# A change to a kernel

A Trainium2 kernel in raw Bass. Each change is traced through the code before it is run; then its result is given, and at the end why.

## The inputs

From the reference program:

~~~python
kernel_name = 'mk_prb_d2_jaxref_r4_d24a75'
~~~

The reference program's inputs, by name, type and shape:

~~~text
L0_attn_x: float32 [2, 2048, 256]
L0_attn_Wq: float32 [256, 256]
L0_attn_bq: float32 [256]
L0_attn_Wk: float32 [256, 256]
L0_attn_bk: float32 [256]
L0_attn_Wv: float32 [256, 256]
L0_attn_bv: float32 [256]
L0_attn_gamma: float32 [256]
L0_attn_beta: float32 [256]
L0_ffn_Wr: float32 [256, 8]
L0_ffn_br: float32 [8]
L0_ffn_W1: float32 [8, 256, 256]
L0_ffn_b1: float32 [8, 256]
L0_ffn_W2: float32 [8, 256, 256]
L0_ffn_b2: float32 [8, 256]
L1_attn_w_qkv: float32 [256, 768]
L1_attn_w_proj: float32 [256, 256]
L1_ffn_router_weight: float32 [16, 256]
L1_ffn_e_bias: float32 [16]
L1_ffn_gate_w: float32 [16, 128, 256]
L1_ffn_up_w: float32 [16, 128, 256]
L1_ffn_down_w: float32 [16, 256, 128]
L1_ffn_sh_gate_w: float32 [256, 256]
L1_ffn_sh_up_w: float32 [256, 256]
L1_ffn_sh_down_w: float32 [256, 256]
~~~

## The kernel

This version passes the check below. Parts that the changes do not touch are left out, as marked.

~~~python
from contextlib import ExitStack
import concourse.bass as bass
from concourse import mybir
P = 128
ALU = mybir.AluOpType
ACT = mybir.ActivationFunctionType
AX = mybir.AxisListType
F32 = mybir.dt.float32
BF16 = mybir.dt.bfloat16
I32 = mybir.dt.int32
U32 = mybir.dt.uint32
class Steps:
# ... lines 13 to 35 left out
def staggered(eng, count, depth, stages, turn=2):
    def edge(steps):
        for i in steps:
# ... lines 39 to 47 left out
def row_sums(nc, lanes, parts):
    tt = nc.vector.tensor_tensor
    each = list(enumerate(parts))
# ... lines 51 to 67 left out
def square_sums(nc, lanes, parts):
    tt = nc.vector.tensor_tensor
    each = [(l, acc, sq.rearrange("p t (w i) -> p t w i", w=8), out) for l, (acc, sq, out) in enumerate(parts)]
# ... lines 71 to 123 left out
def norm_and_project(nc, x_dram, xn_dram, mask_dram, kbias_dram, w, shared, load_ahead, qs_dram, ks_dram, vs_dram, ffn_dram, B, T, C, HEADS,
# ... lines 125 to 129 left out
    TT = 4
    CH = TT * P
    NT = B * T // P
    HT = NT // B
    N = B * T // CH
    NB = N // B
    D = C // HEADS
    E = w["Wr"].shape[1]
    SLOTS = 2
    NQ = vs_dram.shape[0] // B
    HQ = HEADS // NQ
# ... lines 141 to 151 left out
    SUM, NM, VAR, ROOT, REC, NSH, NSL, ZS, MASK = range(9)
# ... lines 153 to 199 left out
    with nc.Block() as block:
        @block.sync
        def _(sp):
# ... lines 203 to 219 left out
            def store(c):
# ... lines 221 to 235 left out
                for q in range(NQ):
                    sp.dma_start(vs_dram[b * NQ + q][:, u * TT:(u + 1) * TT],
# ... lines 238 to 255 left out
            sp.wait_ge(va_out, 16 * NQ * N)
# ... lines 257 to 261 left out
        def _(pool):
# ... lines 263 to 279 left out
            for c in range(N):
                for t0 in AFTER_VALUES.get(c, ()):
                    low(t0)
                last_part(c)
                for t0 in AFTER_OUTPUT.get(c, ()):
# ... lines 285 to 359 left out
        def _(act):
# ... lines 361 to 396 left out
            def take_values(c):
                if c == 0:
                    act.wait_ge(va_set, 1)
                wait(act, va_out, c * (16 * NQ))
# ... lines 401 to 413 left out
            for c in range(N):
                take(c)
                for t0 in AFTER_VALUES.get(c, ()):
# ... lines 417 to 423 left out
                for t0 in AFTER_OUTPUT.get(c, ()):
                    quotient(t0)
        @block.vector
        def _(dve):
# ... lines 428 to 503 left out
                        b2h[:, b:b + 1, :].to_broadcast([P, 2, C]), ALU.mult, ALU.add).then_inc(fo_ok, 1)
            means(0)
            means(1)
            squares(0)
            variances(0)
            roots(0)
            quotient(0)
            quotient(2)
            quotient(4)
            dve.wait_ge(w_in, 16 * 9)
            ts(bqs[:], bq[:], 0.25, None, ALU.mult).then_inc(consts_ok, 1)
            choose(0)
            quotient(6)
            for c in range(N):
                if c == NB:
                    choose(1)
                split(c)
                biased(c)
                for t0 in AFTER_VALUES.get(c, ()):
                    quotient(t0)
                if c == 0:
                    squares(1)
                elif c == 1:
                    variances(1)
                elif c == 2:
                    roots(1)
                elif c == N - 2:
                    zero_sums(0)
                elif c == N - 1:
                    zero_sums(1)
                    ts(st[:, MASK, :], st[:, ZS, :], 0.0, None, ALU.not_equal).then_inc(mask_ok, 1)
                output(c)
                for t0 in AFTER_OUTPUT.get(c, ()):
                    quotient(t0)
            dve.wait_ge(turned, 1)
            ts(kb[:], pg[0:NT, 0:P], -1.0, 2.0 ** 32, ALU.add, ALU.mult).then_inc(kb_ok, 1)
def attention(nc, qs_dram, ks_dram, vs_dram, kbias_dram, mask_dram, att_dram, slots_dram, x_dram, xn_dram, ffn_dram, gamma, x1_dram,
              ahead_a, ahead_r, B, T, C, HEADS, HV, ctx):
    sb = lambda name, shape, dt=F32: ctx.enter_context(nc.sbuf_tensor(name, shape, dt))
    ps = lambda name, shape, dt=F32: ctx.enter_context(nc.psum_tensor(name, shape, dt))
    sem = lambda name: nc.alloc_semaphore(name=name)
    D = C // HEADS
    HQ = 4
    NQ = B * HEADS // HQ
    QB = 512
    NB = T // QB
    KT = T // P
    RT, RC = P // 2, P // 2 - 3 * D
    NEG = -2.0 ** 32
    BF16_ONES = 0x3F803F80
    W1 = 512
    NS = 3
    first = []
    for qt in range(KT):
        for hh in range(0, HQ, 2):
            for i, k0 in enumerate(range(0, (qt + 1) * P, W1)):
                first.append((hh, qt, k0, min(W1, (qt + 1) * P - k0), i))
    groups = []
    for qb in range(NB):
        d = 4 * qb
        for kt in range(d):
            groups.append((qb, [(kt, 0, 512, 0)]))
        groups.append((qb, [(d, 0, 512, 0)]))
        groups.append((qb, [(d + 1, 128, 384, 0), (d + 3, 384, 128, 384)]))
        groups.append((qb, [(d + 2, 256, 256, 0)]))
    NG, N1 = len(groups), len(first)
    ends = [i for i, f in enumerate(first) if f[2] + f[3] == (f[1] + 1) * P]
    last = [max(g for g in range(NG) if groups[g][0] == qb) for qb in range(NB)]
    LAG, NP = 2, 3
    assert NG % NP == 0
    cost1 = [f[3] + 64 for f in first]
    width = [sum(p[2] for p in g[1]) + 64 for g in groups]
    done_at = [max(i for i, f in enumerate(first) if f[1] // 4 == qb) for qb in range(NB)]
    def lead(s):
        return min(0.52, 0.21 + 0.6 * s)
    def plan():
        steps, done, spent, passed, chain_, waiting = [], 0, 0.0, 0.0, [], []
        def chain_step():
            if chain_:
                k, m, qb = chain_.pop(0)
# ... lines 584 to 592 stand in the diff
                done += 1
                chain_step()
                chain_step()
# ... lines 596 to 606 stand in the diff
                if done == NQ * N1:
                    chain_step()
                if n < NQ:
# ... lines 610 to 615 stand in the diff
                    steps.append(("take", vn, last.index(vg), 0))
            if j >= LAG + 1:
                tn, tg = divmod(j - LAG - 1, NG)
                if tg in last:
                    steps.append(("turn", tn, last.index(tg), 0))
        assert done == NQ * N1 and not waiting and not chain_
        return steps
    steps = plan()
    uses = [(kind, n * {"first": N1, "rows": NB, "turn": NB}[kind] + a + 1)
            for kind, n, a, hh in steps if kind in ("first", "rows", "turn")]
    qa = sb("c_qa", [P, 2, HQ, T], BF16)
    ka = sb("c_ka", [P, 2, HQ, T], BF16)
    vh = sb("c_vh", [P, 2, KT, HQ, HV])
    prob = sb("c_prob", [P, NP, HQ, QB])
    osb = sb("c_osb", [P, QB])
    idf = sb("c_idf", [P, P])
    idb = sb("c_idb", [P, P], BF16)
    negk = sb("c_negk", [P, P], BF16)
    cut = sb("c_cut", [P, W1])
    spare = sb("c_spare", [P, 2, W1])
    mx = sb("c_mx", [P, HQ, KT, T // W1])
    nm = sb("c_nm", [P, HQ, KT])
    nr = sb("c_nr", [P, HQ, KT])
    msp = sb("c_msp", [P, HQ, 3, 4], BF16)
    mT = sb("c_mT", [12 * HQ, P], BF16)
    maskq = sb("c_maskq", [P, NQ, KT])
    rec = sb("c_rec", [P, 4, HQ])
    att = sb("c_att", [P, 2, KT, HQ * D])
    G = sb("c_gamma", [P, C])
    TT, NCH, NQB = 4, KT // 4, NQ // B
    part = sb("c_part", [P, NQB, TT, C // NQB])
    ff = sb("c_ff", [P, TT, C])
    stats = sb("c_stats", [P, KT, 6])
    mean, diff, var, root, one, scale = (sb(f"c_{n}", [P, KT]) for n in ("mean", "diff", "var", "root", "one", "scale"))
    g_in, part_in, ahead_in, sum_ok = sem("c_g_in"), sem("c_part_in"), sem("c_ahead_in"), sem("c_sum_ok")
    ahead_chain, x1_ok, x1_out = sem("c_ahead_chain"), sem("c_x1_ok"), sem("c_x1_out")
    A_, R_ = (a.rearrange("p c t e -> p (c t) e") for a in (ahead_a, ahead_r))
    pf = ps("c_pf", [P, 2, 2, W1])
    pst = ps("c_pst", [P, NS, QB])
    po = ps("c_po", [P, QB])
    main_in = [[sem(f"c_main_in{i}_{h}") for h in range(HQ)] for i in range(2)]
    rest_in = [sem(f"c_rest_in{i}") for i in range(2)]
    v_in = [sem(f"c_v_in{i}") for i in range(2)]
    mask_in = sem("c_mask_in")
    const_p = sem("c_const_p")
    main_ok, rest_ok = ([sem(f"c_{n}_ok{i}") for i in range(2)] for n in ("main", "rest"))
    ones_ok, mx_ok = sem("c_ones_ok"), sem("c_mx_ok")
    score_ok = sem("c_score_ok")
    exp_ok = sem("c_exp_ok")
    values_ok = sem("c_values_ok")
    first_ok = sem("c_first_ok")
    max_ok = sem("c_max_ok")
    split_ok = sem("c_split_ok")
    mturn_ok = sem("c_mturn_ok")
    mtake_ok = sem("c_mtake_ok")
    rows_in = sem("c_rows_in")
    take_ok = sem("c_take_ok")
    turn_ok = sem("c_turn_ok")
    att_ok = sem("c_att_ok")
    chain = sem("c_chain")
    chain2 = sem("c_chain2")
    att_out = [sem(f"c_att_out{i}") for i in range(2)]
    spare_ok = sem("c_spare_ok")
    NZ, XW = 24, slots_dram.shape[1]
    NSLOT = slots_dram.shape[0] // P
    TOP_K = 4
    zero = sb("c_zero", [P, NZ, XW])
    zero_ok, filled = sem("c_zero_ok"), sem("c_filled")
    main_at = [RT * (hh % 2) for hh in range(HQ)]
    rest_at = [RT - r for r in main_at]
    EVEN, ODD = slice(0, HQ, 2), slice(1, HQ, 2)
    words = lambda a, r0, s, heads: a[r0:r0 + RC, s, heads, :].bitcast(U32)
    with nc.Block() as block:
        @block.sync
        def _(sp):
            def load(m, s):
                of = lambda a, f, hh: a[f][(m * HQ + hh) * 3 * D:(m * HQ + hh + 1) * 3 * D]
                for hh in range(HQ):
                    r = slice(main_at[hh] + RC, main_at[hh] + RT)
                    sp.dma_start(qa[r, s, hh, :], of(qs_dram, 0, hh)).then_inc(main_in[s][hh], 16)
# ... lines 696 to 715 left out
            for n in range(NQ):
                b = n * HQ // HEADS
                sp.dma_start(maskq[:, n], mask_dram[:, b * KT:(b + 1) * KT]).then_inc(mask_in, 16)
            for kind, n, a, hh in steps:
                if kind == "rows":
# ... lines 721 to 723 left out
                elif kind == "values" and a == NG - 1 and n + 2 < NQ:
                    sp.wait_ge(values_ok, (n + 1) * NG)
                    load(n + 2, n % 2)
            for c in range(NCH):
                sp.wait_ge(x1_ok, c + 1)
                sp.dma_start(x1_dram.rearrange("(n p) c -> p n c", p=P)[:, c * TT:(c + 1) * TT, :], ahead_r[:, c]).then_inc(x1_out, 16)
            sp.wait_ge(x1_out, 16 * NCH)
        @block.gpsimd
        def _(pool):
# ... lines 733 to 776 left out
            for n in range(NQ):
# ... lines 778 to 782 left out
                if n == NQ - 3:
                    for i in range(2):
                        pool.wait_ge(att_out[i], 16 * NQB // 2)
                    for c in range(NCH):
                        sum_ahead(c)
            for i in range(2):
                pool.wait_ge(att_out[i], 16 * NQ // 2)
            pool.wait_ge(filled, 16 * (NSLOT // NZ))
        @block.tensor
        def _(pe):
            pe.wait_ge(const_p, 2)
            used = 0
            def free_slot():
                nonlocal used
                if used >= 2:
                    kind, count = uses[used - 2]
                    if kind == "first":
                        pe.wait_ge(max_ok, count)
                    elif kind == "rows":
# ... lines 802 to 806 left out
            for kind, n, a, hh in steps:
                s = n % 2
                if kind == "first":
# ... lines 810 to 819 left out
                elif kind == "rows":
# ... lines 821 to 824 left out
                elif kind == "score":
# ... lines 826 to 840 left out
                elif kind == "values":
# ... lines 842 to 854 left out
                elif kind == "turn":
# ... lines 856 to 859 left out
                    mm.then_inc(turn_ok, 1)
        @block.scalar
        def _(act):
            for kind, n, g, hh in steps:
                if kind != "score":
                    continue
                u = (n * NG + g) * HQ + hh
                w = sum(p[2] for p in groups[g][1])
                act.wait_ge(score_ok, u + 1)
                if hh == 0:
                    wait(act, values_ok, n * NG + g - (NP - 1))
                nc.scalar.activation(prob[:, g % NP, hh, 0:w], pst[:, u % NS, 0:w], ACT.Exp).then_inc(exp_ok, 1)
        @block.vector
        def _(dve):
            nc.vector.memset(mx[:], 0.0).then_inc(mx_ok, 1)
            for s in range(2):
                nc.vector.memset(words(qa, 0, s, EVEN), BF16_ONES).then_inc(main_ok[s], 1)
                nc.vector.memset(words(qa, RT, s, ODD), BF16_ONES).then_inc(main_ok[s], 1)
                nc.vector.memset(words(qa, RT, s, EVEN), 0).then_inc(rest_ok[s], 1)
                nc.vector.memset(words(qa, 0, s, ODD), 0).then_inc(rest_ok[s], 1)
            dve.wait_ge(mx_ok, 1)
            dve.wait_ge(const_p, 2)
            tt, ts = nc.vector.tensor_tensor, nc.vector.tensor_scalar
            step_a = Steps(dve, ahead_chain)
            def ahead_statistics(src, i):
                for t in (2 * i, 2 * i + 1):
                    ins = nc.vector.bn_stats(stats[:, t, :], src[:, t, :])
                if i == KT // 2 - 1:
                    step_a(ins)
            def ahead_variance(eps):
                me, qe, mo, qo = (stats[:, :, j] for j in (1, 2, 4, 5))
                tt(mean[:], me, mo, ALU.add)
                tt(diff[:], me, mo, ALU.subtract)
                step_a(tt(var[:], qe, qo, ALU.add))
                ts(mean[:], mean[:], 0.5, None, ALU.mult)
                tt(diff[:], diff[:], diff[:], ALU.mult)
                step_a(ts(var[:], var[:], 1.0 / C, eps, ALU.mult, ALU.add))
                step_a(nc.vector.scalar_tensor_tensor(var[:], diff[:], 0.25, var[:], ALU.mult, ALU.add))
                step_a(ts(one[:].bitcast(I32), var[:].bitcast(I32), 1, None, ALU.logical_shift_right))
                step_a(ts(one[:].bitcast(I32), one[:].bitcast(I32), 0x1fbd1df5, None, ALU.add))
            def ahead_scale():
                for _ in range(3):
                    step_a(nc.vector.reciprocal(root[:], one[:]))
                    step_a(tt(root[:], var[:], root[:], ALU.mult))
                    step_a(tt(root[:], root[:], one[:], ALU.add))
                    step_a(ts(one[:], root[:], 0.5, None, ALU.mult))
                step_a(nc.vector.reciprocal(scale[:], one[:]))
            def ahead_normalise(src, i):
                for t in (2 * i, 2 * i + 1):
                    ins = ts(A_[:, t, :], src[:, t, :], mean[:, t:t + 1], scale[:, t:t + 1], ALU.subtract, ALU.mult)
                if i == KT // 2 - 1:
                    step_a(ins)
            def ahead_residual(c, i):
                if i == 0:
                    if c == 0:
                        dve.wait_ge(g_in, 16)
                    step_a(tt(ahead_a[:, c], ahead_a[:, c], G[:].unsqueeze(1).to_broadcast([P, TT, C]), ALU.mult))
                else:
                    tt(ahead_r[:, c], ahead_a[:, c], ahead_r[:, c], ALU.add).then_inc(x1_ok, 1)
                    dve.wait_ge(x1_ok, c + 1)
            H = KT // 2
            def ahead(i):
                if i < H:
                    if i == 0:
                        dve.wait_ge(sum_ok, 2 * NCH)
                    ahead_statistics(A_, i)
                elif i == H:
                    ahead_variance(1e-8)
                elif i == H + 1:
                    ahead_scale()
                elif i < 2 * H + 2:
                    ahead_normalise(A_, i - H - 2)
                elif i < 3 * H + 2:
                    ahead_residual(*divmod(i - 2 * H - 2, 2))
                elif i < 4 * H + 2:
                    ahead_statistics(R_, i - 3 * H - 2)
                elif i == 4 * H + 2:
                    ahead_variance(1e-5)
                elif i == 4 * H + 3:
                    ahead_scale()
# ... lines 940 to 948 stand in the diff
                    slot = used % 2
                    used += 1
                if kind == "first":
                    fh, qt, k0, kn, part = first[a]
                    dve.wait_ge(first_ok, n * N1 + a + 1)
                    if k0 + kn == (qt + 1) * P:
                        e = n * len(ends) + ends.index(a)
                        if e >= 1:
                            dve.wait_ge(max_ok, (e - 1) // len(ends) * N1 + ends[(e - 1) % len(ends)] + 1)
                        for h in range(2):
                            ins = nc.vector.tensor_tensor_reduce(spare[:, h, 0:kn], pf[:, slot, h, 0:kn], cut[:, W1 - kn:], 1.0, 0.0,
                                                                 ALU.add, ALU.max, mx[:, fh + h, qt, part:part + 1])
                        ins.then_inc(max_ok, 1)
                    else:
                        nc.vector.tensor_reduce(mx[:, fh:fh + 2, qt, part], pf[:, slot, :, 0:kn], AX.X, ALU.max).then_inc(max_ok, 1)
                elif kind == "max":
                    of, base = slice(4 * a, 4 * a + 4), (n * NB + a) * 5
                    if hh == 0:
                        dve.wait_ge(max_ok, n * N1 + done_at[a] + 1)
                        nc.vector.tensor_reduce(nm[:, :, of], mx[:, :, of, :], AX.X, ALU.max).then_inc(chain, 1)
                    else:
                        dve.wait_ge(chain, base + hh)
                    if hh == 1:
                        nc.vector.tensor_scalar(nm[:, :, of], nm[:, :, of], 0.0, -1.0, ALU.max, ALU.mult).then_inc(chain, 1)
                    elif hh == 2:
                        nc.vector.tensor_copy(msp[:, :, 0, :], nm[:, :, of]).then_inc(chain, 1)
                    elif hh == 3:
                        tt(nr[:, :, of], nm[:, :, of], msp[:, :, 0, :], ALU.subtract).then_inc(chain, 1)
                    elif hh == 4:
                        nc.vector.tensor_copy(msp[:, :, 1, :], nr[:, :, of]).then_inc(chain, 1)
                    elif hh == 5:
                        tt(msp[:, :, 2, :], nr[:, :, of], msp[:, :, 1, :], ALU.subtract).then_inc(split_ok, 1)
                elif kind == "rows":
                    dve.wait_ge(mturn_ok, n * NB + a + 1)
                    wait(dve, rows_in, (n * NB + a) * 64)
                    nc.vector.tensor_copy(mT[:], pf[:, slot, 0, 0:P // 2].bitcast(BF16)[0:12 * HQ]).then_inc(mtake_ok, 1)
                elif kind == "take":
                    dve.wait_ge(values_ok, n * NG + (last[a] + 1))
                    wait(dve, turn_ok, n * NB + a)
                    nc.vector.tensor_copy(osb[:], po[:]).then_inc(take_ok, 1)
                elif kind == "turn":
                    if n == 0 and a == 0:
                        dve.wait_ge(mask_in, 16 * NQ)
                    dve.wait_ge(turn_ok, n * NB + (a + 1))
                    step = Steps(dve, chain2, n * (3 * NB) + 3 * a)
                    o = pf[:, slot, 0, :].rearrange("p (t h e) -> p t h e", t=4, h=HQ)
                    step(nc.vector.tensor_scalar(rec[:], o[:, :, :, D], 1e-30, None, ALU.max))
                    step(nc.vector.reciprocal(rec[:], rec[:]))
                    step(tt(rec[:], rec[:], over(maskq[:, n, a * 4:a * 4 + 4], HQ), ALU.mult))
                    if a == 0 and n >= 2:
# ... lines 999 to 1006 stand in the diff
    ps = lambda name, shape, dt=F32: ctx.enter_context(nc.psum_tensor(name, shape, dt))
    sem = lambda name: nc.alloc_semaphore(name=name)
    K, TT = C // P, 4
    CH = TT * P
    NCH = T // CH
    NQ = 4
    G = sb("d_gamma", [P, C])
    ident = sb("d_ident", [P, P])
    chunk_view = lambda t: t[:].rearrange("p a b -> p (a b)").rearrange("p (s t c) -> p s t c", s=2, t=TT)
    x, ff, x1, y1 = (chunk_view(t) for t in spare)
    xn = sb("d_xn", [P, 2, TT, C])
    at = sb("d_at", [P, 2, NQ, TT, C // NQ])
    o = sb("d_o", [P, 2, TT, C])
    stats = sb("d_stats", [P, 2, TT, 6])
    mv = sb("d_mv", [P, 2, 2, TT, 2])
    va, rt, rc, nq, nb = (sb(f"d_{n}", [P, 2, 2, TT]) for n in ("va", "rt", "rc", "nq", "nb"))
    xl = sb("e_xl", [P, K, B * M])
    NR, E = prob.shape[1], prob.shape[2]
    NP = C // 32
    L = T // M
    w = sb("e_w", [P, K, 3 * C])
    rw = sb("e_rw", [P, K, E])
    xs = sb("e_xs", [P, 2, K, CH])
    pT = ps("d_pT", [P, K, CH])
    pq = ps("e_pq", [P, 2, CH])
    pv = ps("e_pv", [P, 2, 2, C])
    pl = ps("e_pl", [P, NR, E])
    wp_in, xs_ok = sem("e_w_in"), sem("e_xs_ok")
    xs_out = [sem(f"e_xs_out{i}") for i in range(2)]
    l_ok, prob_ok = sem("e_logits"), sem("e_prob")
    pq_ok, pv_ok = sem("e_pq_ok"), sem("e_pv_ok")
    q_ok, k_ok, v_ok, ls_ok = sem("e_q_ok"), sem("e_k_ok"), sem("e_v_ok"), sem("e_ls_ok")
    w_in, id0, id_ok = sem("d_w_in"), sem("d_id0"), sem("d_id_ok")
    rest_in = [sem(f"d_rest_in{i}") for i in range(2)]
    in_ok = [sem(f"d_in{i}") for i in range(2)]
    chain = [sem(f"d_chain{i}") for i in range(5)]
    o_ok, normed = sem("d_o_ok"), sem("d_normed")
    var_ok = [sem(f"d_var_ok{i}") for i in range(2)]
    root_ok = [sem(f"d_root_ok{i}") for i in range(2)]
    scale_ok = [sem(f"d_scale_ok{i}") for i in range(2)]
    lm_ok, lm_out = sem("e_lm_ok"), sem("e_lm_out")
    x1_ok, y1_ok = sem("d_x1_ok"), sem("d_y1_ok")
    turn_ok = sem("d_turn_ok")
    x1_out = [sem(f"d_x1_out{i}") for i in range(2)]
    y1_out = [sem(f"d_y1_out{i}") for i in range(2)]
    N = B * NCH
    ahead_out = sem("d_ahead_out")
    place = lambda a, n: a.rearrange("(n p) c -> p n c", p=P)[:, n * TT:(n + 1) * TT, :]
    def in_turn(stages):
        for i in range(N + 1):
            for lag, count, body in stages:
                if 0 <= i - lag < count:
                    body(i - lag)
    with nc.Block() as block:
        @block.sync
        def _(sp):
            def load_attention(m):
                s, n = m % 2, NCH + m
                wait(sp, o_ok, m - 1)
                sp.dma_start(xn[:, s], place(xn_dram, n)).then_inc(in_ok[s], 16)
                for q in range(NQ):
                    sp.dma_start(at[:, s, q], att_dram[:, NQ + q, m * TT:(m + 1) * TT, :]).then_inc(in_ok[s], 16)
            def load_rest(m):
                s, n = m % 2, NCH + m
# ... lines 1071 to 1094 stand in the diff
                def body(m):
                    act.wait_ge(var_ok[i], m + 1)
                    nc.scalar.activation(rt[:, i, m % 2], va[:, i, m % 2], ACT.Sqrt).then_inc(root_ok[i], 1)
                return body
            def normalise(i, src, dst, done):
                def body(m):
                    s = m % 2
                    act.wait_ge(scale_ok[i], m + 1)
                    if i == 1 and m >= 2:
                        act.wait_ge(turn_ok, NCH + m - 1)
                        act.wait_ge(y1_out[s], m // 2 * 16)
                    for t in range(TT):
                        ins = nc.scalar.activation(dst[:, s, t, :], src[:, s, t, :], ACT.Identity, bias=nb[:, i, s, t:t + 1],
                                                   scale=nq[:, i, s, t:t + 1])
                    ins.then_inc(done, 1)
                return body
            def take(n):
                act.wait_ge(turn_ok, n + 1)
                wait(act, l_ok, n - 1)
                wait(act, ls_ok, (n - 1) * 2)
                wait(act, xs_out[n % 2], n // 2 * 16)
                nc.scalar.copy(xs[:, n % 2], pT[:]).then_inc(xs_ok, 1)
            def take_queries(n):
                b, u = divmod(n, NCH)
                if n == NCH:
                    act.wait_ge(ahead_out, 16 * NCH)
                for i in range(2):
                    act.wait_ge(pq_ok, n * 4 + (i + 1))
                    nc.scalar.activation(QT[:, b * K + i, u * CH:(u + 1) * CH], pq[:, i, :], ACT.Copy,
                                         scale=0.25).then_inc(q_ok, 1)
                for i in range(2):
                    act.wait_ge(pq_ok, n * 4 + (2 + i + 1))
                    nc.scalar.copy(KT[:, b * K + i, u * CH:(u + 1) * CH], pq[:, i, :]).then_inc(k_ok, 1)
            def take_values(n):
                b, u = divmod(n, NCH)
                for i in range(2):
                    act.wait_ge(pv_ok, n * 2 + (i + 1))
                    dst = V1[:, b, :, u * TT + 2 * i:u * TT + 2 * i + 2, :].rearrange("p q t e -> p t q e")
                    nc.scalar.copy(dst, pv[:, i].rearrange("p t (q e) -> p t q e", q=NP)).then_inc(v_ok, 1)
            def store(m):
                act.wait_ge(x1_ok, m + 1)
                act.dma_start(place(x1_dram, NCH + m), x1[:, m % 2]).then_inc(x1_out[m % 2], 16)
            def store_normed(m):
                act.wait_ge(y1_ok, m + 1)
                act.dma_start(place(rows_dram, NCH + m), y1[:, m % 2]).then_inc(y1_out[m % 2], 16)
            in_turn([(0, N, take), (1, N, take_queries), (1, NCH, normalise(0, o, o, normed)), (2, NCH, root(1)), (0, NCH, root(0)),
                     (2, NCH, store), (1, N, take_values), (3, NCH, normalise(1, x1, y1, y1_ok)), (4, NCH, store_normed)])
            for s in range(2):
                act.wait_ge(x1_out[s], 16 * NCH // 2)
                act.wait_ge(y1_out[s], 16 * NCH // 2)
            act.wait_ge(l_ok, N)
            nc.scalar.activation(prob[:], pl[:], ACT.Sigmoid).then_inc(prob_ok, 1)
        @block.tensor
        def _(pe):
            pe.wait_ge(id_ok, 1)
            def turn(n):
                wait(pe, xs_ok, n)
                if n < NCH:
                    src = ahead[:, n]
                else:
                    pe.wait_ge(y1_ok, n - NCH + 1)
                    src = y1[:, n % 2]
                for k in range(K):
                    for t in range(TT):
                        mm = nc.tensor.transpose(pT[:, k, t * P:(t + 1) * P], src[:, t, k * P:(k + 1) * P], ident[:])
                mm.then_inc(turn_ok, 1)
            def products(n):
                s = n % 2
                pe.wait_ge(xs_ok, n + 1)
                if n == 0:
                    pe.wait_ge(wp_in, 32)
                for i in range(4):
                    if i < 2:
                        wait(pe, k_ok, n * 2 + (i - 1))
                    else:
                        pe.wait_ge(q_ok, n * 2 + (i - 1))
                    for k in range(K):
                        mm = nc.tensor.matmul(pq[:, i % 2, :], w[:, k, i * P:(i + 1) * P], xs[:, s, k, :],
                                              start=(k == 0), stop=(k == K - 1))
                    mm.then_inc(pq_ok, 1)
                for t in range(TT):
                    if t % 2 == 0:
                        wait(pe, v_ok, n * 2 + (t // 2 - 1))
                    for k in range(K):
                        mm = nc.tensor.matmul(pv[:, t // 2, t % 2, :], xs[:, s, k, t * P:(t + 1) * P], w[:, k, 2 * C:],
# ... lines 1180 to 1182 left out
                for t in range(TT):
                    for k in range(K):
                        mm = nc.tensor.matmul(pl[:, n * TT + t, :], xs[:, s, k, t * P:(t + 1) * P],
                                              rw[:, k, :], start=(k == 0), stop=(k == K - 1))
                mm.then_inc(l_ok, 1)
            in_turn([(0, N, turn), (1, N, products)])
# ... lines 1189 to 1196 left out
        def _(dve):
            tt, ts = nc.vector.tensor_tensor, nc.vector.tensor_scalar
            def steps(i, m, per_chunk):
# ... lines 1200 to 1223 left out
            def attended(m):
                s = m % 2
                step = steps(0, m, 3)
                dve.wait_ge(in_ok[s], m // 2 * 80 + 80)
                wait(dve, x1_ok, m - 1)
                ins = tt(o[:, s].rearrange("p t (q e) -> p q t e", q=NQ), at[:, s],
                         xn[:, s].rearrange("p t (q e) -> p q t e", q=NQ), ALU.add)
# ... lines 1231 to 1233 left out
            def normed_attention(m):
                coefficients(steps(1, m, 5), 0, m % 2, m)
            def sum_up(m):
                s = m % 2
                step = steps(4, m, 2)
# ... lines 1239 to 1248 left out
                statistics(steps(2, m, 3), x1[:, s], 1, s, 1e-5)
            def second_norm(m):
                wait(dve, y1_ok, m - 1)
                coefficients(steps(3, m, 5), 1, m % 2, m)
            def pool_rows(n):
                b, u = divmod(n, NCH)
                dve.wait_ge(xs_ok, n + 1)
                for k in range(K):
                    nc.vector.tensor_reduce(xl[:, k, b * M + u * (CH // L):b * M + (u + 1) * (CH // L)],
                                            xs[:, n % 2, k, :].rearrange("p (l n) -> p l n", n=L), AX.X, ALU.add).then_inc(ls_ok, 1)
            in_turn([(1, NCH, normed_attention), (2, NCH, sum_up), (0, NCH, attended), (1, N, pool_rows), (3, NCH, second_norm)])
# ... lines 1260 to 1265 left out
def landmarks_and_kernel3(nc, QL, KL, KS, KTb, Vb, VTb, qbd, KT, V1, tbd, e_bias, comb, rank, picked, ends, place, share, GR, TOPG, TOPK, SCALE, T, M, D, NPR, ctx):
# ... lines 1267 to 1291 left out
    NR, E = comb.shape[1], comb.shape[2]
# ... lines 1293 to 1305 left out
    total, ahead, until = (sb(f"r_{n}", [P, E, NR]) for n in ("total", "ahead", "until"))
# ... lines 1307 to 1327 left out
    with nc.Block() as block:
# ... lines 1329 to 1476 left out
        def _(dve):
# ... lines 1478 to 1492 left out
            def group_scores():
# ... lines 1494 to 1497 left out
                for n, (i, j) in enumerate(pairs):
# ... lines 1499 to 1507 left out
            def count(val, n, items):
                for i0 in items:
                    for after in (True, False):
                        part = []
                        for l, i in enumerate((i0, i0 + 1)):
                            cols = slice(i + 1, n) if after else slice(0, i)
                            if cols.stop > cols.start:
                                part.append((l, i, cols))
                        for l, i, cols in part:
                            me = val[:, :, i:i + 1].to_broadcast([P, NR, cols.stop - cols.start])
                            lanes(l, tt, tmp[:, l, :, cols], me, val[:, :, cols], ALU.is_ge if after else ALU.is_gt)
# ... lines 1519 to 1541 left out
            def take_counts(n, bm, r):
                if n == COUNT:
# ... lines 1544 to 1546 left out
                    lanes(1, nc.vector.tensor_copy, ahead[:], turned(as_rows(pairs_of(0))))
# ... lines 1548 to 1550 left out
            def count_ahead():
# ... lines 1552 to 1554 left out
                both(tt, ahead[:], ahead[:], until[:], ALU.add)
                both(tt, ahead[:], ahead[:], total[:], ALU.subtract)
            def count_tiles():
# ... lines 1558 to 1563 left out
                both(tt, ahead[:], ahead[:], over(start[:], NR), ALU.add)
# ... lines 1565 to 1567 left out
            def find_places(ranks):
                for k in ranks:
                    of_choice(placef[:, k], ahead[:].rearrange("p e t -> p t e"), k)
                    both(nc.vector.tensor_copy, place[:, k], placef[:, k])
# ... lines 1572 to 1637 left out
def inverse(nc, KTb, Vb, VTb, tbd, W, comb, rank, ends, place, share, owner, rows_dram, xrows, slots_dram, early, TOPK, NPR, ITERS,
# ... lines 1639 to 1642 left out
    NG, M = NPR // 4, VTb.shape[2]
# ... lines 1644 to 1648 left out
    NR, E = comb.shape[1], comb.shape[2]
# ... lines 1650 to 1655 left out
    before = sb("r_before", [1, NT, E])
# ... lines 1657 to 1664 left out
    with nc.Block() as block:
        @block.sync
        def _(sp):
            for i, part in enumerate((slice(0, NR // 4), slice(NR // 4, NR))):
                sp.dma_start(xrows[:, part, 0:C], rows_dram.rearrange("(n p) c -> p n c", p=P)[:, part]).then_inc(rows_in[i], 16)
        @block.gpsimd
        def _(pool):
# ... lines 1672 to 1677 left out
            for i, v in enumerate((7.0, 15.0, 13.0)):
# ... lines 1679 to 1684 left out
            for k in range(-(-early // NR)):
# ... lines 1686 to 1692 left out
                for t in range(min(NR, early - k * NR)):
                    if k == 0 and t in (0, NR // 4):
                        pool.wait_ge(rows_in[t // (NR // 4)], 16)
                    scatter(nc, slots_dram, place[:, k, t:t + 1], xrows[:, t, :]).then_inc(sent, 16)
            pool.wait_ge(sent, 16 * early)
        @block.tensor
        def _(pe):
            def iteration(it):
                plan = ((KTb, Vb), (Vb, KTb), (At, X), (At, X), (VTb, B3), (B3, VTb))
                for i, (lhs, rhs) in enumerate(plan):
# ... lines 1703 to 1779 left out
def kernel1(nc, QT, KS, W, wproj, x1_dram, load_ahead, place, share, xrows, slots_dram, early, B, T, C, M, D, ctx):
# ... lines 1781 to 1783 left out
    assert B == 2
    K = C // P
    H8, H = P // D, C // D
    NT = T // P
    N, DEPTH = B * NT, 8
# ... lines 1789 to 1792 left out
    d = sb("k_d", [P, 2, H, M])
    e = sb("k_e", [P, 2, H, M])
    en = sb("k_en", [P, 2, H, M])
    et = sb("k_et", [P, 2, H // 2, P])
    mx, sm, rs = (sb(f"k_{n}", [P, 2, H]) for n in ("mx", "sm", "rs"))
    svt = sb("k_svt", [P, 2, K, P])
    x1 = sb("k_x1", [P, 2, C])
    p1 = ps("k_p1", [P, 2, H, M])
    pt = ps("k_pt", [P, H // 2, P])
# ... lines 1802 to 1806 left out
    TOPK, NR = place.shape[1], place.shape[2]
# ... lines 1808 to 1811 left out
    with nc.Block() as block:
# ... lines 1813 to 1821 left out
        def _(pool):
# ... lines 1823 to 1830 left out
            def send(n, u, s):
                for i in range(early + n * per, min(early + n * per + per, TOPK * NR)):
# ... lines 1833 to 1839 left out
                    scatter(nc, slots_dram, place[:, k, t:t + 1], xrows[:, t, :]).then_inc(sent, 16)
# ... lines 1841 to 1847 left out
        def _(pe):
# ... lines 1849 to 1861 left out
            def turn(n, u, s):
                wait(pe, n_ok, n + 1)
                wait(pe, ta_ok, n)
                for i in range(H // 2):
                    mm = nc.tensor.transpose(pt[:, i, :], en[:, s, 2 * i:2 * i + 2, :].rearrange("p h m -> p (h m)"), ident[:])
                mm.then_inc(t_ok, 1)
            def values(n, u, s):
                wait(pe, ta_ok, n + 1)
                wait(pe, va_ok, n)
                for k in range(K):
                    for g in range(4):
                        mm = nc.tensor.matmul(pv[32 * g:32 * g + 32, k, :], W[:, s * (H // 2) + k * 4 + g, :],
# ... lines 1874 to 1935 left out
def experts(nc, turned_dram, gu, d, w_in, owner, y4_space, x2, slots_dram, parts_dram, out_dram, N, C, I, E, NSH,
# ... lines 1937 to 1939 left out
    K, CH, TT = C // P, 512, 4
    NCH, NR = N // CH, N // P
# ... lines 1942 to 1948 left out
    xT = sb("x_xT", [P, NCH, K, CH])
# ... lines 1950 to 1953 left out
    xs = sb("x_xs", [P, 2, 2, K, P])
# ... lines 1955 to 1961 left out
    py = ps[:, 4:8].rearrange("p (s b) (t c) -> p s (b t) c", s=2, c=C)
# ... lines 1963 to 1967 left out
    xT_in = [sem(f"x_xT_in{i}") for i in range(NCH)]
# ... lines 1969 to 1971 left out
    t_ok, xs_ok, gu_ok, sg_ok, hh_ok, hp_ok, ht_ok, yp_ok, yr_ok = (
        sem(f"x_{n}") for n in ("t_ok", "xs_ok", "gu_ok", "sg_ok", "hh_ok", "hp_ok", "ht_ok", "yp_ok", "yr_ok"))
# ... lines 1974 to 1978 left out
    NQ = NCH * NSH
    with nc.Block() as block:
        @block.sync
        def _(sp):
            for n in range(NU):
# ... lines 1984 to 1987 left out
                if n % 8 == 7 and n // 8 < NCH:
                    sp.dma_start(xT[:, n // 8], turned_dram[n // 8]).then_inc(xT_in[n // 8], 16)
            for i in range(YB):
                sp.wait_ge(back[i], 32 * (NU // YB))
            for c in range(NCH):
# ... lines 1993 to 2010 left out
        def _(pe):
# ... lines 2012 to 2014 left out
            for n in range(NU + 3):
                if n < NU:
                    mine[n] = [pe.value_load(owner[0:1, 2 * n + i:2 * n + i + 1], min_val=0, max_val=E - 1) for i in range(2)]
                    pe.wait_ge(xr_in[n % RB], 16 * (n // RB + 1))
                    if n >= 2:
                        pe.wait_ge(xs_ok, n - 1)
# ... lines 2021 to 2025 left out
                if 0 <= m < NU:
                    pe.wait_ge(xs_ok, m + 1)
                    if m >= 2:
                        pe.wait_ge(hh_ok, m - 1)
                    for i in range(2):
                        e = mine[m][i]
                        for k in range(K):
                            mm = nc.tensor.matmul(pgu[:, m % 2, i, :], xs[:, m % 2, i, k, :],
# ... lines 2034 to 2055 left out
            for q in range(NQ + 1):
                if q < NQ:
# ... lines 2058 to 2080 left out
        def _(act):
            for n in range(NU + 1):
                if n < NU:
# ... lines 2084 to 2086 left out
                    nc.scalar.copy(xs[:, n % 2], pT[:, n % 2]).then_inc(xs_ok, 1)
# ... lines 2088 to 2096 left out
            for q in range(NQ):
# ... lines 2098 to 2104 left out
            store(NCH - 2)
            store(NCH - 1)
            for s in range(2):
                act.wait_ge(out_ok[s], 16 * NCH // 2)
        @block.vector
        def _(dve):
# ... lines 2111 to 2155 left out
            for q in range(NQ + 1):
                if q < NQ:
# ... lines 2158 to 2166 left out
def two_layers(nc, x, Wq, bq, Wk, bk, Wv, bv, gamma, beta, Wr, br, W1, b1, W2, b2, w_qkv, w_proj, router_wT, e_bias,
               gate_w, up_w, down_w, sh_gate_w, sh_up_w, sh_down_w, out):
    B, T, C = x.shape
    N = B * T
    HEADS, HV = 16, 32
    DA = C // HEADS
    NQ = B * HEADS // 4
    NPR = B * HEADS // 2
    M, ITERS = 64, 6
    E, GROUPS, TOP_GROUPS, TOP_K, SCALE = 16, 4, 2, 4, 2.5
    I = gate_w.shape[2]
    NSH = sh_gate_w.shape[1]
    flat = lambda a: a.rearrange("b t c -> (b t) c")
    dram = lambda name, shape, dt=F32: nc.dram_tensor(name, shape, dt).ap()
# ... lines 2181 to 2185 left out
    vs = dram("s_vs", [NQ, P, T // P, 4, HV])
    ffn = dram("s_ffn", [N, C])
    att = dram("s_att", [P, NQ, T // P, 4 * DA])
# ... lines 2189 to 2191 left out
    rows_dram = dram("s_rows", [N, C])
# ... lines 2193 to 2197 left out
    with ExitStack() as kept:
# ... lines 2199 to 2203 left out
        QT = kept.enter_context(nc.sbuf_tensor("QT", [P, B * C // P, T], F32))
        ahead_r, ahead = (QT[:, i * C // P:(i + 1) * C // P].rearrange("p k t -> p (k t)").rearrange("p (n t c) -> p n t c", t=4, c=C)
                          for i in range(2))
        with nc.cleanup_on_exit():
            with ExitStack() as c:
                attention(nc, rows(qs), rows(ks), vs, kbias, mask, att, slots, flat(x), xn, ffn, gamma, x1, ahead, ahead_r,
                          B, T, C, HEADS, HV, c)
        with nc.cleanup_on_exit():
            with ExitStack() as layer:
                place = layer.enter_context(nc.sbuf_tensor("place", [P, TOP_K, N // P], I32))
# ... lines 2214 to 2216 left out
                with ExitStack() as lm:
# ... lines 2218 to 2221 left out
                    KT = xrows[:].rearrange("p n c -> p (n c)")[:, 0:B * C // P * T].rearrange("p (a t) -> p a t", t=T)
                    with ExitStack() as k23:
# ... lines 2224 to 2231 left out
                        with ExitStack() as kv:
# ... lines 2233 to 2236 left out
                            with ExitStack() as c:
                                join_and_project(nc, flat(x), xn, att, ffn, gamma, x1, rows_dram, turned, w_qkv, router_wT, ahead, QT, KT, V1,
                                                 QL, KL, comb, (k2T, inv, invT, qbd), B, T, C, M, c)
                            with ExitStack() as c:
                                landmarks_and_kernel3(nc, QL, KL, KS, *stacked, qbd, KT, V1[:].rearrange("p b q t e -> p (b q) t e"), tbd, e_bias, comb, rank, picked, ends, place, share, GROUPS,
                                        TOP_GROUPS, TOP_K, SCALE, T, M, DA, NPR, c)
                        with ExitStack() as c:
                            inverse(nc, *stacked, tbd, W, comb, rank, ends, place, share, owner, rows_dram, xrows, slots, EARLY, TOP_K, NPR, ITERS, c)
                    gu, d, w_in, load = expert_weights(nc, gate_w, up_w, down_w, sh_gate_w, sh_up_w, sh_down_w, C, I, E, NSH, lm)
                    with ExitStack() as c:
                        kernel1(nc, QT, KS, W, w_proj, x1, load, place, share, xrows, slots, EARLY, B, T, C, M, DA, c)
# ... lines 2248 to 2253 left out
def kernel(**inputs):
# ... lines 2255 to 2269 left out
    for name in _INS:
        v = _np.ascontiguousarray(a[name])
        arrays[f"in_{name}_dram"] = v
        args.append(nc.dram_tensor(f"in_{name}_dram", v.shape, _mybir.dt.from_np(v.dtype), kind="ExternalInput").ap())
    shape = a['L0_attn_x'].shape
    args.append(nc.dram_tensor("out_0_dram", shape, _mybir.dt.float32, kind="ExternalOutput").ap())
# ... lines 2276 to 2278 left out
~~~

## The check

Each version is built for the chip and then run in the instruction-level simulator with its race detector on. The run must end, and the outputs must be finite and agree with the reference within bounds. A version can fail by a data race, a semaphore race, a deadlock, NaN or inf, wrong values, a read of memory that it has not written, or a refusal by the build. The simulator fills memory that was never written with NaN and refuses most reads of bytes that still belong to an earlier tile. The race detector takes semaphore waits and drains, with what follows from them, as order. Queue order serves between TensorE's matmuls and transposes, except in the row-tile case below; on another engine it does not order a compute instruction's write after an earlier compute instruction's read, whatever the distance. It also counts as data races, when nothing orders them, two engines on one PSUM bank and 32-partition quadrant, reads included; two matmuls from different row tiles of one tiling mode into one bank and quadrant; and two Pool instructions in which different Q7 cores both read or both write the same 16 partitions, the cores being counted from each operand's start partition. A wait on an engine's compute instruction covers its earlier compute instructions. Most reads of SBUF or PSUM bytes last written under another tensor's name are refused, padding included.

## Change 1, to the kernel above

~~~diff
--- before.py
+++ after.py
@@ -584,9 +584,10 @@
                 steps.append(("max", m, qb, k))
                 if k == 5:
                     waiting.append((len(steps), m, qb))
-        def first_steps(due):
+        def first_steps(due, most):
             nonlocal done, spent
-            while done < NQ * N1 and spent + cost1[done % N1] / sum(cost1) / 2 <= due:
+            stop = min(NQ * N1, done + most)
+            while done < stop and spent + cost1[done % N1] / sum(cost1) / 2 <= due:
                 m, i = divmod(done, N1)
                 steps.append(("first", m, i, 0))
                 spent += cost1[i] / sum(cost1)
@@ -596,11 +597,13 @@
                 if i in done_at:
                     chain_.extend((k, m, done_at.index(i)) for k in range(6))
                     chain_step()
+        first_steps(lead(0), N1)
         for j in range(NQ * NG + LAG + 1):
             n, g = divmod(j, NG)
+            first_steps(passed + lead(passed), 1)
             for hh in range(HQ):
-                if n < NQ:
-                    first_steps(passed + lead(passed))
+                if hh:
+                    first_steps(passed + lead(passed) - (0.04, 0.02, 0.04)[hh - 1], 1)
                 if waiting and (len(steps) >= waiting[0][0] + 6 or n == NQ):
                     _, m, qb = waiting.pop(0)
                     steps.append(("rows", m, qb, 0))
@@ -610,6 +613,7 @@
                     steps.append(("score", n, g, hh))
                     passed += width[g] / sum(width) / HQ
             if LAG <= j < NQ * NG + LAG:
+                first_steps(passed + lead(passed), 1)
                 vn, vg = divmod(j - LAG, NG)
                 steps.append(("values", vn, vg, 0))
                 if vg in last:
@@ -940,9 +944,13 @@
                 else:
                     ahead_normalise(R_, i - 4 * H - 4)
             LAST = max(j for j, s in enumerate(steps) if s[0] in ("first", "max", "rows"))
+            tall = [2] * H + [6, 9] + [2] * H
+            tall = tall + [4] * H + tall
+            after = [j for j, s in enumerate(steps) if s[0] == "score" and j > LAST]
+            due = {j: sum(tall) * (i + 1) / (len(after) - 10) for i, j in enumerate(after)}
             slices = used = 0
             for j, (kind, n, a, hh) in enumerate(steps):
-                if kind == "score" and j > LAST and hh % 2 == 0 and slices < 5 * H + 4:
+                while slices < len(tall) and sum(tall[:slices + 1]) <= due.get(j, 0):
                     ahead(slices)
                     slices += 1
                 if kind in ("first", "rows", "turn"):
@@ -999,8 +1007,7 @@
                         dve.wait_ge(att_out[n % 2], 16 * (n // 2))
                     dst = att[:, n % 2, a * 4:a * 4 + 4, :].rearrange("p t (h d) -> p t h d", d=D)
                     tt(dst, o[:, :, :, 0:D], rec[:].unsqueeze(3).to_broadcast([P, 4, HQ, D]), ALU.mult).then_inc(att_ok, 1)
-            for i in range(slices, 5 * H + 4):
-                ahead(i)
+            assert slices == len(tall) == 5 * H + 4
 def join_and_project(nc, x_dram, xn_dram, att_dram, ffn_dram, gamma, x1_dram, rows_dram, turned_dram, wqkv, router_w, ahead, QT, KT,
                      V1, QL, KL, prob, spare, B, T, C, M, ctx):
     sb = lambda name, shape, dt=F32: ctx.enter_context(nc.sbuf_tensor(name, shape, dt))
@@ -1071,24 +1078,27 @@
                 wait(sp, x1_ok, m - 1)
                 sp.dma_start(x[:, s], place(x_dram, n)).then_inc(rest_in[s], 16)
                 sp.dma_start(ff[:, s], place(ffn_dram, n)).then_inc(rest_in[s], 16)
-            def store_turned(n):
-                sp.wait_ge(xs_ok, n + 1)
-                sp.dma_start(turned_dram[n], xs[:, n % 2]).then_inc(xs_out[n % 2], 16)
+            load_attention(0)
             sp.dma_start(w[:], wqkv.rearrange("(k p) n -> p k n", p=P)).then_inc(wp_in, 16)
             sp.dma_start(rw[:], router_w.rearrange("(k p) e -> p k e", p=P)).then_inc(wp_in, 16)
-            load_attention(0)
             sp.dma_start(G[:], gamma.unsqueeze(0).to_broadcast([P, C])).then_inc(w_in, 16)
             load_rest(0)
-            for n in range(NCH):
-                sp.dma_start(place(rows_dram, n), ahead[:, n]).then_inc(ahead_out, 16)
             load_attention(1)
-            in_turn([(1, NCH - 1, lambda m: load_rest(m + 1)), (2, NCH - 2, lambda m: load_attention(m + 2)), (1, N, store_turned)])
-            for s in range(2):
-                sp.wait_ge(xs_out[s], 16 * N // 2)
-            sp.wait_ge(ahead_out, 16 * NCH)
+            load_rest(1)
+            for m in range(2, NCH):
+                load_attention(m)
+                load_rest(m)
         @block.gpsimd
         def _(pool):
             set_identity(nc, pool, ident, id0, id_ok)
+            for n in range(N):
+                pool.wait_ge(xs_ok, n + 1)
+                pool.dma_start(turned_dram[n], xs[:, n % 2]).then_inc(xs_out[n % 2], 16)
+                if n < NCH:
+                    pool.dma_start(place(rows_dram, n), ahead[:, n]).then_inc(ahead_out, 16)
+            for s in range(2):
+                pool.wait_ge(xs_out[s], 16 * N // 2)
+            pool.wait_ge(ahead_out, 16 * NCH)
         @block.scalar
         def _(act):
             def root(i):
~~~

### Trace

1. Hunks in order.
 - `first_steps(due, most)`: caps the number of `first` steps per call. Touches the list `steps`, hence the order on the engines that walk it and `pf` slots.
 - Preamble `first_steps(lead(0), N1)`. Then one call per group, one each for hh 1..3 with 0.04, 0.02, 0.04 taken off, and none at hh 0.
 - One more call before each `values`.
 - `tall`, `after`, `due`: when DVE runs the 44 slices of `ahead`.
 - The tail loop is replaced by an assert.
 - join: SP loads in a new order, with no stores left. `turned_dram` and `rows_dram` stores move to Pool, with `xs_out`, `ahead_out`, `xs_ok`.

2. Sizes. `pv` of `[P, 2, 2, C]` and HEADS 16 fit C=256, D=16. `NG % NP == 0` and halves of NCH fit T=2048: KT=16, NB=4, NCH=4, NQ=8. Groups per qb are 3, 7, 11, 15, so NG=36 and 36 % 3 = 0. `first` holds 8+16+24+32 = 80 entries.

3. DVE slices. H=8. `tall` is 18 entries, then 18+8+18 = 44 = 5*8+4. Its sum is 47+32+47 = 126. Can `len(after) - 10` be zero or too small? The firsts run up to 0.52 of an n ahead, so LAST lies about half an n from the end and some 60 scores or more follow. `due` passes 126 ten scores before the end, so the while loop empties the list. `used` and the chain order of `ahead` are unchanged, as slices still run in order on DVE. This closes.

4. join, SP. `load_attention(m)` keeps `wait(sp, o_ok, m - 1)` and `load_rest(m)` keeps `wait(sp, x1_ok, m - 1)`. Could the new order block? `load_attention(3)` stands behind `load_rest(2)`, which needs x1_ok 1, from sum_up(0). DVE runs sum_up(0) at i=2, before attended(3) at i=3, and its inputs were loaded first. m=2 needs only o_ok 1 and x1_ok 1. No cycle is seen. Buffer reuse rests on the same waits as the loads had before.

5. join, Pool. n=0: wait xs_ok 1, store `xs[:, 0]`, store `ahead[:, 0]`. ACT `take(2)` waits xs_out[0] ≥ 16, so `xs[:, 0]` is not overwritten early, and DMA 2 of that parity follows that wait. At n=NCH ACT waits `ahead_out` 64 before it writes the half of QT that is `ahead`. The four stores need only xs_ok 1..4, given by take(0..3), earlier on ACT. The final waits 16*4 and 64 moved with the stores. The Trainium skill's DMA page (DMA: Bandwidth & Descriptors) says that only the full count means landed; only full counts are used. Plain copies from Pool are legal.

6. Plan: what must come before what? A score in query block qb uses the query rows that carry the negated maximum. The `rows` step (PE turn of `msp`, DVE `mT` with `mtake_ok`, SP with `rows_in`, 64 per step) supplies them. So `rows(n, qb)` must precede the first score of qb on the PE queue. The passing plan relied on the lead. Does the new one still?

7. Costs. `cost1` is kn+64. Cumulative sums per n: qb0 3072, qb1 10752, qb2 23040, qb3 39936. `width` per group is 576, 576, 320 for qb0, with total 19712. A score adds 0.0073 in groups 0 and 1, and 0.0041 in group 2. While s is small, passed+lead is 0.21+1.6s, or 8387 + 63898s in cost units. The offsets 0.04 and 0.02 are 1597 and 799.

8. Preamble: limit 8387. After qb0 (8 firsts) come qt4, 5, 6: 3072+1536+1792+2048 = 8448, the last at 8000+224 = 8224. Next needs 8736, so it stops. The chain of qb0 ended three firsts after index 7 and nine follow, so `rows(0,0)` is emitted at j=0, hh=0, before its score. Four firsts of qb1 (576 each) remain.

9. Walk n=0:
 - j=0: start 8387, no. hh1 8854-1597, no. hh2 9320-799 = 8521, no. hh3 9787-1597, no.
 - j=1, s=0.0292: start 10254 ≥ 8736, now 9024. hh1 10721-1597 = 9124 < 9312, no. hh2 10388, yes, 9600. hh3 10058 ≥ 9888, yes, 10176.
 - j=2, s=0.0584: start 12121, yes, 10752. qb1 is complete, chain k=0. hh1 12380-1597 = 10783 < 11040, no. hh2 12640-799 = 11841, yes, 11328, k=1,2. hh3 12900-1597 = 11303 < 11616, no.
 - before `values` of j=2, s=0.0747: 13160, yes, 11904, k=3,4.
 - j=3 start: cost 192, 12000 ≤ 13160, yes, k=5: `waiting` receives the current length.

10. At j=3, hh=0 the test is `len(steps) >= waiting[0][0] + 6 or n == NQ`. The length has grown by 0 and n=0. So `("score", 0, 3, 0)` is appended first, and g=3 is the first group of qb=1. `rows(0, 1)` comes several steps later. The margins are hundreds of units, so rounding does not matter.

11. Is the walk consistent with the passing code? There the hh calls have no offset and no cap: firsts reach 10752 at s=0.0365 and k=5 falls at j=2, hh=0. Then score, score, first, score, score, values, first make 7 steps ≥ 6, and `rows(0, 1)` is appended just before score(0,3,0). The old plan met the need by one step; the new one misses it.

12. Consequence. PE walks `steps` in order. The score lines (826 to 840) are left out. A kernel ordered by `rows_in` must have PE wait for the second batch, 128, before this score. The transpose that leads to it, through mturn_ok, mtake_ok and the SP load, lies behind that score on PE. PE then never reaches it; DVE, ACT and SP stop in turn. The asserts of `plan` only count work, so the build's own checks there do not notice.

13. Weighing. The join and slice changes close. The plan fault is fixed by the list, on every schedule, and comes early in attention. With the expected wait it is a hang; without one, a race or wrong values on the query rows. The hang is the forecast.

Verdict before the run: it deadlocks (chance of passing: 7 in 100).

### Result

The version deadlocked.

~~~text
DeadlockException: Deadlock detected!
simulate(): machine quiescent with 8 timeline(s) still parked — deadlock:
  Core 0: PE waits for SP, SP waits for DVE, DVE waits for PE.
  Core 0: PE is stuck at I-3651 (EventSemaphore, just before kernel.py:839): c_rows_in (Sem135) is 64 and must be >= 128. SP I-3071 (DMACopy, kernel.py:716) would add 16, but SP is stuck at it; 123 more instructions would add to it.
  Core 0: SP is stuck at I-3071 (DMACopy, kernel.py:716): c_mtake_ok (Sem134) is 1 and must be >= 2. DVE I-13070 (TensorCopy, kernel.py:992) would add 1, but comes 9 instructions after I-13059, where DVE is stuck; 30 more instructions would add to it.
  Core 0: DVE is stuck at I-13059 (TensorReduce, kernel.py:971): c_first_ok (Sem130) is 27 and must be >= 28. PE I-3657 (Matmult, kernel.py:821) would add 1, but comes 4 instructions after I-3651, where PE is stuck; 612 more instructions would add to it.
  Core 0: PL is stuck at I-3406 (Iota, kernel.py:761): c_values_ok (Sem129) is 1 and must be >= 36. PE I-3676 (Matmult, kernel.py:854) would add 1, but comes 18 instructions after I-3651, where PE is stuck; 286 more instructions would add to it.
  Core 0: ACT is stuck at I-10368 (EventSemaphore, just before kernel.py:875): c_score_ok (Sem127) is 12 and must be >= 13. PE I-3652 (Matmult, kernel.py:839) would add 1, but comes 1 instruction after I-3651, where PE is stuck; 1139 more instructions would add to it.
~~~

## Trying a fix

Step 10 found it: PE at `c_rows_in` 64 of 128 lacks `rows(0, 1)`; SP's `c_mtake_ok` 1 of 2 and DVE's `c_first_ok` 27 of 28 follow. The same slip recurs at group 10, two steps after `max` 5. A due `rows` must override the six-step delay.

~~~diff
--- before.py
+++ after.py
@@ -605,5 +605,5 @@
                 if hh:
                     first_steps(passed + lead(passed) - (0.04, 0.02, 0.04)[hh - 1], 1)
-                if waiting and (len(steps) >= waiting[0][0] + 6 or n == NQ):
+                if waiting and (len(steps) >= waiting[0][0] + 6 or n == NQ or waiting[0][1:] == (n, groups[g][0])):
                     _, m, qb = waiting.pop(0)
                     steps.append(("rows", m, qb, 0))
~~~

The pending batch is now emitted before the first score of its query block. The patch needs `max` 5 to precede that score: for block 1 it comes at the start of j=3, for block 2 before `values` of j=9, and block 3 and later n have over a group to spare. Each `rows` still precedes the next chain's write of `msp`. The risk is a hidden fault in the left-out lines or in the moved stores, which looks small. Chance of passing: 86 in 100.

The patched version passed the check.

The pass confirms that each `rows` now precedes the scores that read its rows; the patched version was not run on a chip. The patch cures the fault and gives up only the six-step spacing where a batch is due. It cannot help if `max` 5 itself comes late, and `plan` has no assert for that. No run isolates group 10 or the moved stores: the passing run covers both, but that the slip would recur at group 10 rests on the recount alone.

## Why change 1 failed

The deciding rule is from the code: in attention the streams of PE, ACT, DVE and SP follow `steps`, so a `rows` step has to be listed before the first score that waits for its data. Before the change nothing enforced this; at block 1 the uncapped `first` calls without offsets left one step to spare over the six-step delay. A chip would hang too, since the semaphore waits form the same cycle (not run).

The trace in hindsight. The forecast was right. Steps 9 and 10 decided it: recounting gives 20 firsts from the preamble, 3 at j = 1, 3 at j = 2 and 1 at the start of j = 3, 27 in all, which agrees with the message. The twelve scores of groups 0 to 2 agree with it as well. Step 11's surplus of one step in the earlier kernel also recounts.

Step 12 rested on left-out PE lines, inferring a wait for 128 before the score; the message confirms it and settles step 13's alternative of a race or wrong values. Step 2 inferred the shapes. The closings of steps 3 to 5 concern lines that the patched version keeps. The trace stopped at the first block that slips, block 1, and the same slip at group 10 was named only with the fix.

To carry over. When a change slows or caps one stream of a generated step list, replay the list with its real costs up to the first consumer of each block. Check that the producer step is appended before it, including any rule that delays the producer by a count of steps.
